# A change to a kernel

A Trainium2 kernel in raw Bass. Each change is traced through the code before it is run; then its result is given, and at the end why.

## The inputs

The reference program's inputs, by name, type and shape:

~~~text
L0_attn_x: float32 [4, 512, 128]
L0_attn_Wq: float32 [128, 128]
L0_attn_Wk: float32 [128, 128]
L0_attn_Wv: float32 [128, 128]
L0_attn_Wg: float32 [128, 128]
L0_attn_Wgk1: float32 [128, 16]
L0_attn_Wgk2: float32 [16, 128]
L0_attn_bgk2: float32 [128]
L0_attn_gamma: float32 [128]
L0_attn_beta: float32 [128]
L0_attn_Wout: float32 [128, 128]
L0_ffn_w1_w: float32 [512, 128]
L0_ffn_w1_s: float32 [512]
L0_ffn_w2_w: float32 [512, 128]
L0_ffn_w2_s: float32 [512]
L0_ffn_h1_w: float32 [512, 512]
L0_ffn_h1_s: float32 [512]
L0_ffn_h2_w: float32 [512, 512]
L0_ffn_h2_s: float32 [512]
L0_ffn_w3_w: float32 [128, 512]
L0_ffn_w3_s: float32 [128]
~~~

## The kernel

This version passes the check below. Parts that the changes do not touch are left out, as marked.

~~~python
from contextlib import ExitStack
import concourse.bass as bass
from concourse import mybir
P = 128
F32 = mybir.dt.float32
F32R = mybir.dt.float32r
ALU = mybir.AluOpType
ACT = mybir.ActivationFunctionType
EPS = 1e-5
GATE_SCALE = 1.0 / 16.0
SILU_SET, GELU_SET = "silu_and_others", "gelu_and_others"
def gla_ffn_kernel(nc, x, Wq, Wk, Wv, Wg, Wgk1, Wgk2, bgk2, gamma, beta, Wout,
                   w1_w, w1_s, w2_w, w2_s, h1_w, h1_s, h2_w, h2_s, w3_w, w3_s, out):
    B, L, HID = x.shape
    RANK = Wgk1.shape[1]
    D_HID = w1_w.shape[0]
    HEADS = 16
    DH = HID // HEADS
    TILES = L // P
    OB = D_HID // P
    assert HID == P and L == 512 and DH == 8 and OB == 4
    with ExitStack() as ctx:
        def sb(name, shape, dt=F32):
            return ctx.enter_context(nc.sbuf_tensor(name, shape, dt))
        def sem(name):
            return ctx.enter_context(nc.semaphore(name))
# ... lines 27 to 31 left out
        x_hi, x_lo, f1_hi, f1_lo, lo_abs = arena(
# ... lines 33 to 41 left out
        rep_f, y = arena(
            "place_y", 4 * ROW, ("rep_f", [P, DH, P], F32, 0), ("y", [P, 4, L], F32, 0))
        x_tok = sb("x_tok", [P, B, TILES, HID])
        proj_raw = sb("proj_raw", [P, 4, HID])
        proj_hi = sb("proj_hi", [P, 5, HID], F32R)
        proj_lo = sb("proj_lo", [P, 5, HID], F32R)
# ... lines 48 to 51 left out
        wout_beta = sb("wout_beta", [P, HID])
        VECS = 4 * OB + 4
        vec_rows = sb("vec_rows", [VECS, P])
        vec_cols = sb("vec_cols", [P, VECS])
        scales = vec_cols[:, 0:4 * OB].rearrange("p (n o) -> p n o", o=OB)
        w3_col, bgk2_col, gamma_col, beta_col = (vec_cols[:, 4 * OB + n:4 * OB + n + 1] for n in range(4))
# ... lines 58 to 61 left out
        w3_hi = sb("w3_hi", [P, OB, HID], F32R)
        w3_lo = sb("w3_lo", [P, OB, HID], F32R)
        ident = sb("ident", [P, P])
        center = sb("center", [P, P])
        rep = sb("rep", [P, DH, P], F32R)
        lo_sums = sb("lo_sums", [P, 4])
        lo_any = sb("lo_any", [P, 4])
        lo_flag = sb("lo_flag", [1, 1], mybir.dt.int32)
        ones = sb("ones", [P, 1])
        half_neg = sb("half_neg", [P, TILES])
        eps = sb("eps", [P, TILES])
        kv_tok = sb("kv_tok", [P, B, TILES, 2 * HID])
# ... lines 74 to 81 stand in the diff
        o_acc = sb("o_acc", [P, L])
        o_stats = sb("o_stats", [P, TILES, 6])
        o_mv = sb("o_mv", [P, TILES, 2])
        o_var = sb("o_var", [P, TILES])
        o_rstd = sb("o_rstd", [P, TILES])
        og = sb("og", [P, L])
# ... lines 88 to 91 left out
        x2 = sb("x2", [P, TILES, HID])
        x2_hi = sb("x2_hi", [P, L], F32R)
        x2_lo = sb("x2_lo", [P, L], F32R)
        SLOTS = 3
        full = sb("full", [P, SLOTS, L])
        e_minus = sb("e_minus", [P, TILES])
        e_shift = sb("e_shift", [P, TILES])
        yT = sb("yT", [P, L])
        e_stats = sb("e_stats", [P, TILES, 6])
        e_mv = sb("e_mv", [P, TILES, 2])
        e_var = sb("e_var", [P, TILES])
        e_rstd = sb("e_rstd", [P, TILES])
# ... lines 104 to 110 stand in the diff
        vecs_ready = sem("vecs_ready")
        wout_loaded = sem("wout_loaded")
        w12_loaded = sem("w12_loaded")
        h1_loaded = sem("h1_loaded")
# ... lines 115 to 117 left out
        consts_ready = sem("consts_ready")
        rep_ready = sem("rep_ready")
        proj_hi_ready = sem("proj_hi_ready")
        proj_lo_ready = sem("proj_lo_ready")
# ... lines 122 to 133 left out
        beta_part_ready = sem("beta_part_ready")
        beta_part_added = sem("beta_part_added")
        xT_ready = sem("xT_ready")
        x_hi_ready = sem("x_hi_ready")
        x_lo_ready = sem("x_lo_ready")
        kv_ready = sem("kv_ready")
        kv_copied = sem("kv_copied")
        z_ready = sem("z_ready")
        q_ready = sem("q_ready")
        g_ready = sem("g_ready")
        q_hi_ready = sem("q_hi_ready")
        q_lo_ready = sem("q_lo_ready")
        silu_g_ready = sem("silu_g_ready")
        z_abs_ready = sem("z_abs_ready")
        z_min_ready = sem("z_min_ready")
        z_exp_ready = sem("z_exp_ready")
        z_ln_ready = sem("z_ln_ready")
        z_log_ready = sem("z_log_ready")
        gate_ready = sem("gate_ready")
        u_ready = sem("u_ready")
# ... lines 154 to 163 left out
        o_rstd_ready = sem("o_rstd_ready")
# ... lines 165 to 167 left out
        x1_ready = sem("x1_ready")
# ... lines 169 to 199 left out
        x_rows = x.rearrange("b (j p) c -> b p j c", p=P)
        out_rows = out.rearrange("b (j p) c -> b p j c", p=P)
        def tile(j):
            return slice(j * P, (j + 1) * P)
# ... lines 204 to 214 left out
        WB = len(weight_banks)
        lo_groups = [(w12_lo[:].rearrange("p n d -> p (n d)"), 2),
                     (h_lo[:, 0].rearrange("p c d -> p (c d)"), 2 + OB),
                     (h_lo[:, 1].rearrange("p c d -> p (c d)"), 2 + 2 * OB),
                     (w3_lo[:].rearrange("p c d -> p (c d)"), WB)]
# ... lines 220 to 226 left out
        def out_bank(layer, o):
            return F[((2 * o + 1) % 4, o, (o + 2) % 4)[layer]]
        def full_block(layer, o):
            if (layer, o) not in ON_POOL:
# ... lines 231 to 242 stand in the diff
                sp.dma_start(vec_rows[n * OB:(n + 1) * OB, :],
                             v.rearrange("(o p) -> o p", p=P)).then_inc(vecs_loaded, 16)
# ... lines 245 to 251 stand in the diff
            sp.dma_start(wout[:], Wout).then_inc(wout_loaded, 16)
            sp.dma_start(h_raw[:, 0], h1_w.rearrange("(o p) c -> p o c", p=P)).then_inc(h1_loaded, 16)
            sp.dma_start(h_raw[:, 1], h2_w.rearrange("(o p) c -> p o c", p=P)).then_inc(h2_loaded, 16)
            sp.dma_start(w3_raw[:], w3_w).then_inc(w3_loaded, 16)
            def store_out(b):
                sp.wait_ge(out_ready, TILES * (b + 1) + 1)
                sp.dma_start(out_rows[b], out_tok[:, b]).then_inc(out_stored, 16)
            with sp.Fori(0, B) as b:
                store_out(b)
            sp.wait_ge(out_stored, 16 * B)
        @block.gpsimd
        def _(pool):
            nc.gpsimd.memset(ident[:], 0.0).then_inc(consts_zero, 1)
            nc.gpsimd.memset(rep_f[:], 0.0).then_inc(consts_zero, 1)
            nc.gpsimd.memset(center[:], -1.0 / P).then_inc(consts_zero, 1)
            pool.wait_ge(consts_zero, 1)
            nc.gpsimd.affine_select(out=ident[:], in_=ident[:], compare_op=ALU.not_equal, fill=1.0, base=0,
                                    pattern=[[-1, P]], channel_multiplier=1).then_inc(consts_ready, 1)
            pool.wait_ge(consts_zero, 2)
            rep_v = rep_f[:].rearrange("p k (h v) -> p k h v", v=DH)
            nc.gpsimd.affine_select(out=rep_v, in_=rep_v, compare_op=ALU.not_equal, fill=1.0, base=0,
                                    pattern=[[-1, DH], [-DH, HEADS], [0, DH]],
                                    channel_multiplier=1).then_inc(consts_ready, 1)
            nc.gpsimd.memset(half_neg[:], -0.5).then_inc(consts_ready, 1)
            nc.gpsimd.memset(eps[:], EPS).then_inc(consts_ready, 1)
            nc.gpsimd.memset(ones[:], 1.0).then_inc(consts_ready, 1)
            pool.wait_ge(consts_zero, 3)
            nc.gpsimd.affine_select(out=center[:], in_=center[:], compare_op=ALU.not_equal, fill=1.0 - 1.0 / P, base=0,
                                    pattern=[[-1, P]], channel_multiplier=1).then_inc(consts_ready, 1)
            pool.wait_ge(consts_ready, 6)
            def outer_products(b, tiles):
                for j in tiles:
                    if j == 0:
                        if not (isinstance(b, int) and b == 0):
                            pool.wait_ge(uT_ready, DH * b)
                    pool.wait_ge(kv_copied, 2 * b + j // 2 + 1)
                    k_b = kv_tok[:, b, j, 0:HID].rearrange("p (h k) -> p k h", k=DH)
                    v_b = kv_tok[:, b, j, HID:2 * HID].rearrange("p (h v) -> p h v", v=DH)
                    nc.gpsimd.tensor_tensor(
# ... lines 291 to 296 stand in the diff
                    if k == 1:
                        if not (isinstance(b, int) and b == 0):
                            pool.wait_ge(oT_ready, b)
                        first = y[:, 0]
                    else:
                        pool.wait_ge(summed, (DH - 1) * b + k - 1)
                        first = o_acc[:]
                    nc.gpsimd.tensor_tensor(o_acc[:], first, y[:, k % 4], ALU.add).then_inc(summed, 1)
# ... lines 305 to 311 left out
            def e_rstd_of(b):
# ... lines 313 to 316 left out
                nc.gpsimd.tensor_tensor(e_shift[:], e_minus[:], e_rstd[:], ALU.mult).then_inc(e_shift_ready, 1)
            def rest(b, layer, o):
# ... lines 319 to 321 left out
                nc.gpsimd.tensor_tensor(lo[:, o], full_block(layer, o), hi[:, o].bitcast(F32),
                                        ALU.subtract).then_inc(pool_rested, 1)
            def first_layer(b, f, follows):
# ... lines 325 to 327 left out
                if follows:
                    sum_over_k(b + 1, (1,))
                if f is not None:
                    e_rstd_of(f)
                if follows:
                    sum_over_k(b + 1, (2,))
            def step(a, f, follows):
                sum_over_k(a, range(3, DH))
                if follows:
                    outer_products(a + 1, (0,))
                o_rstd_of(a)
                if follows:
                    outer_products(a + 1, (1, 2))
                r_rstd_of(a)
# ... lines 342 to 349 stand in the diff
            r_rstd_of(0)
            outer_products(1, (3,))
            first_layer(0, None, True)
            with pool.Fori(0, B - 2) as i:
                step(i + 1, i, True)
            step(B - 1, B - 2, False)
            e_rstd_of(B - 1)
        @block.tensor
        def _(pe):
            def three_passes(ps, wh, wl, mh, ml, start=True, stop=True, before_lo=None):
                nc.tensor.matmul(ps, wh, mh, start=start, stop=False)
                nc.tensor.matmul(ps, wl, mh, start=False, stop=False)
# ... lines 362 to 387 stand in the diff
                    last.then_inc(kv_ready, 1)
# ... lines 389 to 404 stand in the diff
                        pe.wait_ge(q_lo_ready, 1)
                    else:
                        pe.wait_ge(x2_ready, TILES * b)
                        pe.wait_ge(e_sum_ready, b)
                elif k == 1:
                    if isinstance(b, int) and b == 0:
                        pe.wait_ge(kv_copied, 1)
                    else:
                        pe.wait_ge(x2_lo_ready, b)
                else:
                    pe.wait_ge(y_ready, DH * b + k - 1)
                nc.tensor.matmul(A[k % 2][:], rep[:, k], q_hi[:, b], start=True, stop=False)
                nc.tensor.matmul(A[k % 2][:], rep[:, k], q_lo[:, b], start=False, stop=True).then_inc(q_rep_ready, 1)
            def transpose_u(b, k):
                if k == 0:
                    pe.wait_ge(u_ready, TILES * (b + 1))
                    if not (isinstance(b, int) and b == 0):
# ... lines 422 to 428 stand in the diff
                    pe.wait_ge(scanned, DH * b + k - 1)
                for j in range(TILES):
                    last = nc.tensor.transpose(A[2 + k % 2][:, tile(j)], u_tok[:, j, k], ident[:])
                last.then_inc(uT_ready, 1)
            def transpose_o(b):
                pe.wait_ge(summed, (DH - 1) * (b + 1))
                for j in range(TILES):
                    last = nc.tensor.transpose(A[2][:, tile(j)], o_acc[:, tile(j)], ident[:])
                last.then_inc(oT_ready, 1)
            def center_o(b):
                nc.tensor.matmul(A[3][:], center[:], o_acc[:], start=True, stop=True).then_inc(centered, 1)
            def project_beta(b):
# ... lines 441 to 447 stand in the diff
                for j in range(TILES):
                    last = nc.tensor.matmul(A[0][:, tile(j)], og[:, tile(j)], wout[:], start=True, stop=True)
                last.then_inc(r_ready, 1)
            def transpose_x2(b):
                for j in range(TILES):
                    pe.wait_ge(x2_ready, TILES * b + j + 1)
                    last = nc.tensor.transpose(A[1][:, tile(j)], x2[:, j], ident[:])
                last.then_inc(x2T_ready, 1)
# ... lines 456 to 462 left out
            def ffn_in(b, o, with_lo):
# ... lines 464 to 469 left out
                for n, ready in ((0, a_ready), (1, b_ready)):
                    bank = F[(2 * o + n) % 4]
# ... lines 472 to 480 left out
            def ffn_hidden(b, layer, o, with_lo):
                src_hi = hidden[layer - 1][0]
                bank = out_bank(layer, o)
# ... lines 484 to 499 left out
            def ffn_hidden_rest(b, layer, o):
                for c in range(OB):
                    pe.wait_ge(*rested(b, layer - 1, c))
                    last = nc.tensor.matmul(out_bank(layer, o)[:], h_hi[:, layer - 1, c, tile(o)],
                                            hidden[layer - 1][1][:, c], start=False, stop=(c == OB - 1))
                last.then_inc(hid_ready, 1)
            def ffn_out(b, with_lo):
# ... lines 507 to 512 left out
                for c in range(OB):
                    pe.wait_ge(*rested(b, 2, c))
                    last = nc.tensor.matmul(W3_BANK[:], w3_hi[:, c], f1_lo[:, c], start=False, stop=(c == OB - 1))
                last.then_inc(w3_ready, 1)
            def transpose_y(b):
                pe.wait_ge(yT_ready, b + 2)
                for j in range(TILES):
                    last = nc.tensor.transpose(Y_BANK[:, tile(j)], yT[:, tile(j)], ident[:])
                last.then_inc(y_tok_ready, 1)
            def weight_bank(n):
# ... lines 523 to 529 stand in the diff
                    last = nc.tensor.transpose(F[n % 4][:, tile(j)], w, ident[:])
                last.then_inc(wT_ready, 1)
            def count_lo():
                pe.wait_ge(lo_any_ready, 1)
                pe.wait_ge(wT_lo_ready, WB)
                for n in range(len(lo_groups)):
                    last = nc.tensor.matmul(F[3][0:1, 0:1], lo_any[:, n:n + 1], ones[:], start=(n == 0),
                                            stop=(n == len(lo_groups) - 1))
                last.then_inc(lo_count_ready, 1)
# ... lines 539 to 586 left out
            def rows(with_lo):
                first_layer(0, None, with_lo, True)
                with pe.Fori(0, B - 2) as i:
                    step(i + 1, i, with_lo, True)
                step(B - 1, B - 2, with_lo, False)
                for layer in (1, 2):
                    for o in range(OB):
                        ffn_hidden(B - 1, layer, o, with_lo)
                        ffn_hidden_rest(B - 1, layer, o)
                ffn_out(B - 1, with_lo)
                transpose_y(B - 1)
            pe.wait_ge(consts_ready, 1)
# ... lines 599 to 657 stand in the diff
            pe.wait_ge(setup_done, 1)
            pe.wait_ge(lo_flag_ready, 1)
            has_lo = pe.value_load(lo_flag[0:1, 0:1], min_val=0, max_val=1)
            with pe.If(has_lo):
                rows(True)
            with pe.Else():
# ... lines 664 to 697 stand in the diff
            def keep_x2(b):
                act.wait_ge(x2_ready, TILES * (b + 1))
                nc.scalar.copy(x_tok[:, b], x2[:]).then_inc(x2_kept, 1)
            def round_x2(b):
                act.wait_ge(x2T_ready, b + 1)
                if not (isinstance(b, int) and b == 0):
                    act.wait_ge(b_ready, OB * b)
                nc.scalar.copy(x2_hi[:], A[1][:]).then_inc(x2_hi_ready, 1)
            def ffn_silu(b, o):
# ... lines 707 to 711 left out
                nc.scalar.activation(full[:, o % SLOTS], F[(2 * o) % 4][:], ACT.Silu,
                                     scale=scales[:, 0, o:o + 1]).then_inc(silu_a_ready, 1)
            def ffn_round(b, o):
                act.wait_ge(f1_ready, OB * b + o + 1)
                nc.scalar.copy(f1_hi[:, o], full_block(0, o)).then_inc(f1_hi_ready, 1)
            def ffn_gelu(b, layer, o):
# ... lines 718 to 721 left out
                bank = out_bank(layer, o)
                nc.scalar.activation(hidden[layer][0][:, o], bank[:], ACT.Gelu,
                                     scale=scales[:, 1 + layer, o:o + 1]).then_inc(gelu_hi_ready, 1)
                act.wait_ge(gelu_hi_ready, n)
                nc.scalar.activation(full_block(layer, o), bank[:], ACT.Gelu,
                                     scale=scales[:, 1 + layer, o:o + 1]).then_inc(gelu_ready, 1)
# ... lines 728 to 730 left out
            def out_normalise(b):
                act.wait_ge(e_rstd_ready, b + 1)
                act.wait_ge(e_shift_ready, b + 1)
                for j in range(TILES):
                    nc.scalar.activation(out_tok[:, b, j], out_tok[:, b, j], ACT.Identity, scale=e_rstd[:, j:j + 1],
                                         bias=e_shift[:, j:j + 1]).then_inc(out_ready, 1)
# ... lines 737 to 743 left out
            def weight_bank_hi(n):
                act.wait_ge(wT_ready, n + 1)
                nc.scalar.copy(weight_banks[n][1], F[n % 4][:]).then_inc(wT_hi_ready, 1)
            def first_layer(b, f):
# ... lines 748 to 751 left out
                nc.scalar.preload_act_table_set(GELU_SET)
# ... lines 753 to 756 left out
            def step(a, f):
# ... lines 758 to 762 left out
                round_x2(a)
                ffn_gelu(f, 2, 3)
                nc.scalar.preload_act_table_set(SILU_SET)
                scale_y(f)
# ... lines 767 to 810 stand in the diff
            first_layer(0, None)
            with act.Fori(0, B - 2) as i:
                step(i + 1, i)
            step(B - 1, B - 2)
            last_row = B - 1
            for layer in (1, 2):
                for o in range(OB):
                    ffn_gelu(last_row, layer, o)
            scale_y(last_row)
# ... lines 820 to 844 stand in the diff
                if k == 0:
                    dve.wait_ge(gate_ready, b + 1)
                if k >= 2:
                    dve.wait_ge(y_ready, DH * b + k - 1)
                elif not (isinstance(b, int) and b == 0):
                    dve.wait_ge(y_ready, DH * b)
                nc.vector.tensor_tensor_scan(state[:, k % 2], gate[:, b], A[2 + k % 2][:], 0.0,
                                             ALU.mult, ALU.add).then_inc(scanned, 1)
            def read_out(b, k):
                dve.wait_ge(q_rep_ready, DH * b + k + 1)
                dve.wait_ge(scanned, DH * b + k + 1)
                if k >= 4:
                    dve.wait_ge(summed, (DH - 1) * b + max(k - 4, 1))
                elif not (isinstance(b, int) and b == 0):
                    dve.wait_ge(summed, (DH - 1) * b)
                nc.vector.tensor_tensor(y[:, k % 4], A[k % 2][:], state[:, k % 2], ALU.mult).then_inc(y_ready, 1)
            def statistics(b, bank, stats, stats_ready, mv, mv_ready, var, var_ready):
                for j in range(TILES):
                    nc.vector.bn_stats(stats[:, j], bank[:, tile(j)]).then_inc(stats_ready, 1)
# ... lines 864 to 868 left out
                nc.vector.tensor_tensor(var[:], mv[:, :, 1], eps[:], ALU.add).then_inc(var_ready, 1)
            def normalise(dst, dst_ready, bank, mv, rstd):
                for j in range(TILES):
                    nc.vector.tensor_scalar(dst[:, j], bank[:, tile(j)], mv[:, j, 0:1], rstd[:, j:j + 1],
                                            ALU.subtract, ALU.mult).then_inc(dst_ready, 1)
            def o_statistics(b):
                dve.wait_ge(oT_ready, b + 1)
                statistics(b, A[2], o_stats, o_stats_ready, o_mv, o_mv_ready, o_var,
                           o_var_ready)
# ... lines 878 to 886 stand in the diff
                                               ALU.mult).then_inc(gated, 1)
            def add_x(b):
                dve.wait_ge(r_ready, b + 1)
                dve.wait_ge(o_rstd_ready, b + 1)
                for j in range(TILES):
                    nc.vector.scalar_tensor_tensor(A[0][:, tile(j)], A[0][:, tile(j)], o_rstd[:, j:j + 1],
                                                   x_tok[:, b, j], ALU.mult, ALU.add).then_inc(x1_ready, 1)
                dve.wait_ge(x1_ready, TILES * (b + 1))
                statistics(b, A[0], r_stats, r_stats_ready, r_mv, r_mv_ready, r_var,
                           r_var_ready)
            def x2_normalise(b):
                dve.wait_ge(r_rstd_ready, b + 1)
                if not (isinstance(b, int) and b == 0):
                    dve.wait_ge(x2T_ready, b)
                    dve.wait_ge(x2_kept, b)
                normalise(x2, x2_ready, A[0], r_mv, r_rstd)
            def rest_of_x2(b):
                dve.wait_ge(x2_hi_ready, b + 1)
                nc.vector.tensor_tensor(x2_lo[:], A[1][:], x2_hi[:].bitcast(F32), ALU.subtract).then_inc(x2_lo_ready, 1)
            def ffn_product(b, o):
                bank = F[(2 * o + 1) % 4]
                dve.wait_ge(b_ready, OB * b + o + 1)
                dve.wait_ge(silu_a_ready, OB * b + o + 1)
                nc.vector.scalar_tensor_tensor(full_block(0, o), bank[:], scales[:, 1, o:o + 1], full[:, o % SLOTS],
                                               ALU.mult, ALU.mult).then_inc(f1_ready, 1)
            def rest(b, layer, o):
# ... lines 913 to 919 left out
                nc.vector.tensor_tensor(lo[:, o], full_block(layer, o), hi[:, o].bitcast(F32),
                                        ALU.subtract).then_inc(dve_rested, 1)
# ... lines 922 to 938 left out
            def weight_bank_lo(n):
                dve.wait_ge(wT_hi_ready, n + 1)
                _, hi, lo, _ = weight_banks[n]
                nc.vector.tensor_tensor(lo, F[n % 4][:], hi.bitcast(F32), ALU.subtract).then_inc(wT_lo_ready, 1)
# ... lines 943 to 960 left out
            def step(a, f, follows):
# ... lines 962 to 970 left out
                read_out(a, 7)
# ... lines 972 to 974 left out
                o_statistics(a)
                apply_gate(a)
                rest(f, 2, 0)
                add_x(a)
                rest(f, 2, 1)
                x2_normalise(a)
                rest(f, 2, 2)
                rest_of_x2(a)
                if follows:
                    scan(a + 1, 0)
                rest(f, 2, 3)
                if follows:
                    scan(a + 1, 1)
# ... lines 988 to 1048 stand in the diff
            flag_lo()
            dve.sem_inc(setup_done, 1)
            dve.sem_inc(out_ready, 1)
            dve.sem_inc(e_sum_ready, 1)
            dve.sem_inc(yT_ready, 1)
            scan(1, 0)
            scan(1, 1)
            first_layer(0, None, True)
            with dve.Fori(0, B - 2) as i:
                step(i + 1, i, True)
            step(B - 1, B - 2, False)
            last_row = B - 1
# ... lines 1061 to 1083 left out
~~~

## The check

Each version is built for the chip and then run in the instruction-level simulator with its race detector on. The run must end, and the outputs must be finite and agree with the reference within bounds. A version can fail by a data race, a semaphore race, a deadlock, NaN or inf, wrong values, a read of memory that it has not written, or a refusal by the build. The simulator fills memory that was never written with NaN and refuses most reads of bytes that still belong to an earlier tile.

## Change 1, to the kernel above

~~~diff
--- before.py
+++ after.py
@@ -74,8 +74,7 @@
         q_hi = sb("q_hi", [P, B, L], F32R)
         q_lo = sb("q_lo", [P, B, L], F32R)
         silu_g = sb("silu_g", [P, B, L])
-        z_a = sb("z_a", [P, L])
-        z_log = sb("z_log", [P, L])
+        z_a = sb("z_a", [P, 2, L])
         gate = sb("gate", [P, B, L])
         u_tok = sb("u_tok", [P, TILES, DH, P])
         state = sb("state", [P, 2, L])
@@ -104,7 +103,8 @@
         A = [ctx.enter_context(nc.psum_tensor(f"att{i}", [P, L], F32)) for i in range(4)]
         F = [ctx.enter_context(nc.psum_tensor(f"ffn{i}", [P, L], F32)) for i in range(4)]
         x_loaded = [sem(f"x_loaded{b}") for b in range(B)]
-        proj_loaded = sem("proj_loaded")
+        kv_w_loaded = sem("kv_w_loaded")
+        qg_w_loaded = sem("qg_w_loaded")
         gk_loaded = sem("gk_loaded")
         vecs_loaded = sem("vecs_loaded")
         vecs_turned = sem("vecs_turned")
@@ -231,12 +231,18 @@
                 return out_bank(layer, o)[:]
             return full[:, o % SLOTS]
         W3_BANK, Y_BANK = F[2], A[0]
+        X_BANK = (A[0], F[0], F[1], F[2])
+        Z_BANK = (A[3], F[3], F[0], F[1])
+        KV_BANKS = ((A[1], A[2]), (F[3], F[2]), (F[3], F[2]), (F[3], F[2]))
+        Q_BANK = (A[0], F[0], F[0], F[0])
+        G_BANK = (F[1], F[1], F[2], F[3])
+        U_ON_DVE = (2, 3)
         block = ctx.enter_context(nc.Block())
         @block.sync
         def _(sp):
             sp.dma_start(x_tok[:, 0], x_rows[0]).then_inc(x_loaded[0], 16)
-            for n, w in enumerate((Wk, Wv, Wq, Wg)):
-                sp.dma_start(proj_raw[:, n, :], w).then_inc(proj_loaded, 16)
+            for n, w in enumerate((Wk, Wv)):
+                sp.dma_start(proj_raw[:, n, :], w).then_inc(kv_w_loaded, 16)
             sp.dma_start(wgk1[:], Wgk1).then_inc(gk_loaded, 16)
             sp.dma_start(wgk2[:], Wgk2).then_inc(gk_loaded, 16)
             for n, v in enumerate((w1_s, w2_s, h1_s, h2_s)):
@@ -245,7 +251,10 @@
             for n, v in enumerate((w3_s, bgk2, gamma, beta)):
                 sp.dma_start(vec_rows[4 * OB + n:4 * OB + n + 1, :],
                              v.rearrange("(o p) -> o p", p=P)).then_inc(vecs_loaded, 16)
-            for b in range(1, B):
+            sp.dma_start(x_tok[:, 1], x_rows[1]).then_inc(x_loaded[1], 16)
+            for n, w in enumerate((Wq, Wg)):
+                sp.dma_start(proj_raw[:, 2 + n, :], w).then_inc(qg_w_loaded, 16)
+            for b in range(2, B):
                 sp.dma_start(x_tok[:, b], x_rows[b]).then_inc(x_loaded[b], 16)
             for n, w in enumerate((w1_w, w2_w)):
                 sp.dma_start(w12_raw[:, n], w.rearrange("(o p) c -> p o c", p=P)).then_inc(w12_loaded, 16)
@@ -291,6 +300,10 @@
                         u_tok[:, j].rearrange("p k (h v) -> p k h v", v=DH),
                         v_b.unsqueeze(1).to_broadcast([P, DH, HEADS, DH]),
                         k_b.unsqueeze(3).to_broadcast([P, DH, HEADS, DH]), ALU.mult).then_inc(u_ready, 1)
+            def log_gate(b):
+                pool.wait_ge(z_min_ready, b + 1)
+                pool.wait_ge(z_ln_ready, b + 1)
+                nc.gpsimd.tensor_tensor(gate[:, b], gate[:, b], z_a[:, b % 2], ALU.subtract).then_inc(z_log_ready, 1)
             def sum_over_k(b, ks):
                 for k in ks:
                     pool.wait_ge(y_ready, DH * b + k + 1)
@@ -342,8 +355,14 @@
                 if follows:
                     outer_products(a + 1, (3,))
                 first_layer(a, f, follows)
-            outer_products(0, range(TILES))
-            sum_over_k(0, range(1, DH))
+            outer_products(0, [j for j in range(TILES) if j not in U_ON_DVE])
+            log_gate(0)
+            log_gate(1)
+            sum_over_k(0, (1,))
+            log_gate(2)
+            sum_over_k(0, (2, 3))
+            log_gate(3)
+            sum_over_k(0, range(4, DH))
             outer_products(1, (0,))
             o_rstd_of(0)
             outer_products(1, (1, 2))
@@ -362,26 +381,26 @@
                 if before_lo is not None:
                     pe.wait_ge(*before_lo)
                 return nc.tensor.matmul(ps, wh, ml, start=False, stop=stop)
-            def front_banks(b):
-                return A if b == 0 else F
             def transpose_x(b):
                 pe.wait_ge(x_loaded[b], 16)
-                if b >= 2:
-                    pe.wait_ge(q_lo_ready, b)
-                for j in range(TILES):
-                    last = nc.tensor.transpose(front_banks(b)[0][:, tile(j)], x_tok[:, b, j, :], ident[:])
+                for j in range(TILES):
+                    last = nc.tensor.transpose(X_BANK[b][:, tile(j)], x_tok[:, b, j, :], ident[:])
                 last.then_inc(xT_ready, 1)
             def project_kv(b):
-                pe.wait_ge(x_hi_ready, b + 1)
-                pe.wait_ge(x_lo_ready, b + 1)
+                if b == 0:
+                    pe.wait_ge(x_hi_ready, 1)
+                    pe.wait_ge(x_lo_ready, 1)
+                    pe.wait_ge(proj_lo_ready, 1)
                 kv_h = proj_hi[:, 0:2, :].rearrange("p n c -> p (n c)")
                 kv_l = proj_lo[:, 0:2, :].rearrange("p n c -> p (n c)")
                 for pair in range(2):
-                    if b >= 2:
+                    if b == 1:
+                        pe.wait_ge(*((z_min_ready, 2), (x_lo_ready, 4))[pair])
+                    elif b >= 2:
                         pe.wait_ge(kv_copied, 2 * (b - 1) + pair + 1)
                     for half in range(2):
                         t = tile(2 * pair + half)
-                        ps = front_banks(b)[1 + pair][:, half * 2 * HID:(half + 1) * 2 * HID]
+                        ps = KV_BANKS[b][pair][:, half * 2 * HID:(half + 1) * 2 * HID]
                         nc.tensor.matmul(ps, x_hi[:, b, t], kv_h, start=True, stop=False)
                         nc.tensor.matmul(ps, x_hi[:, b, t], kv_l, start=False, stop=False)
                         last = nc.tensor.matmul(ps, x_lo[:, b, t], kv_h, start=False, stop=True)
@@ -389,16 +408,19 @@
             def project(b, n, bank, ready):
                 three_passes(bank[:], proj_hi[:, n], proj_lo[:, n], x_hi[:, b], x_lo[:, b]).then_inc(ready, 1)
             def project_z(b):
-                if b == 0:
-                    pe.wait_ge(proj_lo_ready, 2)
-                if b >= 2:
-                    pe.wait_ge(z_log_ready, b)
-                project(b, 4, front_banks(b)[3], z_ready)
+                pe.wait_ge(proj_lo_ready, 2)
+                pe.wait_ge(x_lo_ready, b + 1)
+                project(b, 4, Z_BANK[b], z_ready)
             def project_q(b):
-                project(b, 2, front_banks(b)[0], q_ready)
+                pe.wait_ge(proj_lo_ready, 3)
+                if b == 1:
+                    pe.wait_ge(z_min_ready, 3)
+                elif b >= 2:
+                    pe.wait_ge(q_lo_ready, b)
+                project(b, 2, Q_BANK[b], q_ready)
             def project_g(b):
-                pe.wait_ge(*((q_lo_ready, B), (kv_copied, 2 * B - 1), (kv_copied, 2 * B), (z_log_ready, B))[b])
-                project(b, 3, F[b], g_ready)
+                pe.wait_ge(*((z_min_ready, 4), (beta_part_added, 1), (kv_copied, 2 * B), (kv_copied, 2 * B - 1))[b])
+                project(b, 3, G_BANK[b], g_ready)
             def replicate_q(b, k):
                 if k == 0:
                     if isinstance(b, int) and b == 0:
@@ -422,7 +444,7 @@
                         pe.wait_ge(o_stats_ready, TILES * b)
                 elif k == 1:
                     if isinstance(b, int) and b == 0:
-                        pe.wait_ge(z_log_ready, 1)
+                        pe.wait_ge(z_min_ready, 1)
                     else:
                         pe.wait_ge(gated, b)
                 else:
@@ -441,7 +463,7 @@
                 pe.wait_ge(silu_g_ready, b + 1)
                 pe.wait_ge(wout_beta_ready, 1)
                 for j in range(TILES):
-                    last = nc.tensor.matmul(F[b][:, tile(j)], silu_g[:, b, tile(j)], wout_beta[:], start=True, stop=True)
+                    last = nc.tensor.matmul(G_BANK[b][:, tile(j)], silu_g[:, b, tile(j)], wout_beta[:], start=True, stop=True)
                 last.then_inc(beta_part_ready, 1)
             def project_out(b):
                 pe.wait_ge(gated, b + 1)
@@ -523,7 +545,7 @@
                 blocks, _, _, loaded = weight_banks[n]
                 pe.wait_ge(*loaded)
                 if n < 4:
-                    pe.wait_ge(beta_part_added, n + 1)
+                    pe.wait_ge(*((q_lo_ready, B), (beta_part_added, 2), (beta_part_added, 3), (beta_part_added, 4))[n])
                 else:
                     pe.wait_ge(wT_lo_ready, n - 3)
                 for j, w in enumerate(blocks):
@@ -599,59 +621,51 @@
             transpose_x(0)
             pe.wait_ge(gk_loaded, 32)
             nc.tensor.transpose(A[3][0:RANK, 0:P], wgk1[:], ident[:]).then_inc(gk1T_ready, 1)
-            pe.wait_ge(vecs_loaded, 16 * 8)
-            nc.tensor.transpose(A[1][:, 0:VECS], vec_rows[:], ident[0:VECS, 0:VECS]).then_inc(vecs_turned, 1)
+            project_kv(0)
             pe.wait_ge(gk1T_copied, 1)
             nc.tensor.matmul(A[3][:, P:2 * P], wgk1T[:], wgk2[:], start=True, stop=True).then_inc(gk12_ready, 1)
-            pe.wait_ge(vecs_ready, 1)
-            pe.wait_ge(proj_lo_ready, 1)
-            project_kv(0)
-            project_q(0)
+            pe.wait_ge(vecs_loaded, 16 * 8)
+            nc.tensor.transpose(F[3][:, 0:VECS], vec_rows[:], ident[0:VECS, 0:VECS]).then_inc(vecs_turned, 1)
             project_z(0)
             transpose_x(1)
+            pe.wait_ge(vecs_ready, 1)
+            project_q(0)
+            project_z(1)
+            transpose_x(2)
+            transpose_u(0, 0)
+            transpose_u(0, 1)
             pe.wait_ge(rep_ready, 1)
             replicate_q(0, 0)
             replicate_q(0, 1)
-            project_kv(1)
-            project_z(1)
-            project_q(1)
-            transpose_u(0, 0)
-            transpose_u(0, 1)
-            transpose_x(2)
-            project_kv(2)
             project_z(2)
-            project_q(2)
-            for k in (2, 3):
+            transpose_x(3)
+            for k in range(2, DH):
                 transpose_u(0, k)
                 replicate_q(0, k)
-            transpose_x(3)
-            project_kv(3)
-            project_z(3)
-            project_q(3)
-            for k in (4, 5, 6):
-                transpose_u(0, k)
-                replicate_q(0, k)
-            for b in range(B):
-                project_g(b)
-            transpose_u(0, 7)
-            replicate_q(0, 7)
-            for b in range(B):
-                project_beta(b)
-            weight_bank(0)
-            weight_bank(1)
+                if k == 3:
+                    project_z(3)
+                elif k == 4:
+                    project_kv(1)
+                elif k == 5:
+                    project_q(1)
+                elif k == 6:
+                    project_g(0)
+            project_kv(2)
             transpose_o(0)
             center_o(0)
-            weight_bank(2)
-            weight_bank(3)
-            weight_bank(4)
+            project_beta(0)
+            project_q(2)
             project_out(0)
-            weight_bank(5)
-            weight_bank(6)
-            weight_bank(7)
+            project_kv(3)
+            project_q(3)
+            for b in range(1, B):
+                project_g(b)
+            weight_bank(0)
+            for b in range(1, B):
+                project_beta(b)
             transpose_x2(0)
-            weight_bank(8)
-            weight_bank(9)
-            weight_bank(10)
+            for n in range(1, WB):
+                weight_bank(n)
             count_lo()
             transpose_u(1, 0)
             transpose_u(1, 1)
@@ -664,34 +678,33 @@
                 rows(False)
         @block.scalar
         def _(act):
-            def front_banks(b):
-                return A if b == 0 else F
             def round_x(b):
                 act.wait_ge(xT_ready, b + 1)
-                nc.scalar.copy(x_hi[:, b], front_banks(b)[0][:]).then_inc(x_hi_ready, 1)
+                nc.scalar.copy(x_hi[:, b], X_BANK[b][:]).then_inc(x_hi_ready, 1)
             def copy_kv(b):
                 for pair in range(2):
                     act.wait_ge(kv_ready, 2 * b + pair + 1)
                     nc.scalar.copy(kv_tok[:, b, 2 * pair:2 * pair + 2, :].rearrange("p j c -> p (j c)"),
-                                   front_banks(b)[1 + pair][:]).then_inc(kv_copied, 1)
+                                   KV_BANKS[b][pair][:]).then_inc(kv_copied, 1)
             def round_q(b):
                 act.wait_ge(q_ready, b + 1)
-                nc.scalar.copy(q_hi[:, b], front_banks(b)[0][:]).then_inc(q_hi_ready, 1)
+                nc.scalar.copy(q_hi[:, b], Q_BANK[b][:]).then_inc(q_hi_ready, 1)
             def log_part(b):
                 act.wait_ge(z_ready, b + 1)
-                if b >= 1:
-                    act.wait_ge(z_log_ready, b)
-                nc.scalar.activation(z_a[:], front_banks(b)[3][:], ACT.Abs, bias=bgk2_col).then_inc(z_abs_ready, 1)
+                if b >= 2:
+                    act.wait_ge(z_log_ready, b - 1)
+                z = z_a[:, b % 2]
+                nc.scalar.activation(z, Z_BANK[b][:], ACT.Abs, bias=bgk2_col).then_inc(z_abs_ready, 1)
                 act.wait_ge(z_abs_ready, b + 1)
-                nc.scalar.activation(z_a[:], z_a[:], ACT.Exp, scale=-1.0).then_inc(z_exp_ready, 1)
+                nc.scalar.activation(z, z, ACT.Exp, scale=-1.0).then_inc(z_exp_ready, 1)
                 act.wait_ge(z_exp_ready, b + 1)
-                nc.scalar.activation(z_a[:], z_a[:], ACT.Ln, bias=1.0).then_inc(z_ln_ready, 1)
+                nc.scalar.activation(z, z, ACT.Ln, bias=1.0).then_inc(z_ln_ready, 1)
             def gates(b):
                 act.wait_ge(z_log_ready, b + 1)
-                nc.scalar.activation(gate[:, b], z_log[:], ACT.Exp, scale=GATE_SCALE).then_inc(gate_ready, 1)
+                nc.scalar.activation(gate[:, b], gate[:, b], ACT.Exp, scale=GATE_SCALE).then_inc(gate_ready, 1)
             def silu_of_g(b):
                 act.wait_ge(g_ready, b + 1)
-                nc.scalar.activation(silu_g[:, b], F[b][:], ACT.Silu).then_inc(silu_g_ready, 1)
+                nc.scalar.activation(silu_g[:, b], G_BANK[b][:], ACT.Silu).then_inc(silu_g_ready, 1)
             def fold_beta():
                 act.wait_ge(wout_loaded, 16)
                 nc.scalar.activation(wout_beta[:], wout[:], ACT.Identity, scale=beta_col).then_inc(wout_beta_ready, 1)
@@ -767,44 +780,47 @@
                 first_layer(a, f)
             nc.scalar.preload_act_table_set("natural_log_exp_and_others")
             round_x(0)
-            act.wait_ge(proj_loaded, 64)
-            nc.scalar.copy(proj_hi[:, 0:4], proj_raw[:]).then_inc(proj_hi_ready, 1)
+            act.wait_ge(kv_w_loaded, 32)
+            nc.scalar.copy(proj_hi[:, 0:2], proj_raw[:, 0:2]).then_inc(proj_hi_ready, 1)
             act.wait_ge(gk1T_ready, 1)
             nc.scalar.copy(wgk1T[:], A[3][0:RANK, 0:P]).then_inc(gk1T_copied, 1)
-            act.wait_ge(vecs_turned, 1)
-            nc.scalar.copy(vec_cols[:], A[1][:, 0:VECS]).then_inc(vecs_ready, 1)
+            act.wait_ge(consts_ready, 2)
+            nc.scalar.copy(rep[:], rep_f[:]).then_inc(rep_ready, 1)
+            copy_kv(0)
             act.wait_ge(gk12_ready, 1)
             nc.scalar.copy(proj_hi[:, 4], A[3][:, P:2 * P]).then_inc(proj_hi_ready, 1)
-            copy_kv(0)
-            round_q(0)
+            act.wait_ge(vecs_turned, 1)
+            nc.scalar.copy(vec_cols[:], F[3][:, 0:VECS]).then_inc(vecs_ready, 1)
             act.wait_ge(vecs_ready, 1)
             log_part(0)
+            act.wait_ge(qg_w_loaded, 32)
+            nc.scalar.copy(proj_hi[:, 2:4], proj_raw[:, 2:4]).then_inc(proj_hi_ready, 1)
             round_x(1)
-            act.wait_ge(consts_ready, 2)
-            nc.scalar.copy(rep[:], rep_f[:]).then_inc(rep_ready, 1)
             gates(0)
+            round_q(0)
+            log_part(1)
+            round_x(2)
+            gates(1)
+            log_part(2)
+            round_x(3)
+            gates(2)
+            log_part(3)
+            copy_kv(1)
+            gates(3)
+            nc.scalar.preload_act_table_set(SILU_SET)
+            fold_beta()
+            round_q(1)
+            silu_of_g(0)
+            copy_kv(2)
+            round_q(2)
+            copy_kv(3)
+            round_q(3)
             for b in range(1, B):
-                copy_kv(b)
-                log_part(b)
-                round_q(b)
-                gates(b)
-                if b + 1 < B:
-                    round_x(b + 1)
-            fold_beta()
-            for b in range(B):
                 silu_of_g(b)
             weight_bank_hi(0)
-            weight_bank_hi(1)
-            weight_bank_hi(2)
-            weight_bank_hi(3)
-            weight_bank_hi(4)
-            weight_bank_hi(5)
-            weight_bank_hi(6)
-            weight_bank_hi(7)
             round_x2(0)
-            weight_bank_hi(8)
-            weight_bank_hi(9)
-            weight_bank_hi(10)
+            for n in range(1, WB):
+                weight_bank_hi(n)
             act.wait_ge(g_ready, B)
             for n in range(len(lo_groups)):
                 sum_lo(n)
@@ -820,25 +836,25 @@
             out_normalise(last_row)
         @block.vector
         def _(dve):
-            def front_banks(b):
-                return A if b == 0 else F
             def rest_of_x(b):
                 dve.wait_ge(x_hi_ready, b + 1)
-                nc.vector.tensor_tensor(x_lo[:, b], front_banks(b)[0][:], x_hi[:, b].bitcast(F32),
+                nc.vector.tensor_tensor(x_lo[:, b], X_BANK[b][:], x_hi[:, b].bitcast(F32),
                                         ALU.subtract).then_inc(x_lo_ready, 1)
+            def outer_product(j):
+                dve.wait_ge(kv_copied, j // 2 + 1)
+                k_b = kv_tok[:, 0, j, 0:HID].rearrange("p (h k) -> p k h", k=DH)
+                v_b = kv_tok[:, 0, j, HID:2 * HID].rearrange("p (h v) -> p h v", v=DH)
+                nc.vector.tensor_tensor(
+                    u_tok[:, j].rearrange("p k (h v) -> p k h v", v=DH),
+                    v_b.unsqueeze(1).to_broadcast([P, DH, HEADS, DH]),
+                    k_b.unsqueeze(3).to_broadcast([P, DH, HEADS, DH]), ALU.mult).then_inc(u_ready, 1)
             def min_z(b):
-                bank = front_banks(b)[3]
                 dve.wait_ge(z_abs_ready, b + 1)
-                nc.vector.tensor_scalar(bank[:], bank[:], bgk2_col, 0.0, ALU.add, ALU.min).then_inc(z_min_ready, 1)
-            def log_gate(b):
-                dve.wait_ge(z_min_ready, b + 1)
-                dve.wait_ge(z_ln_ready, b + 1)
-                if b >= 1:
-                    dve.wait_ge(gate_ready, b)
-                nc.vector.tensor_tensor(z_log[:], front_banks(b)[3][:], z_a[:], ALU.subtract).then_inc(z_log_ready, 1)
+                nc.vector.tensor_scalar(gate[:, b], Z_BANK[b][:], bgk2_col, 0.0, ALU.add,
+                                        ALU.min).then_inc(z_min_ready, 1)
             def rest_of_q(b):
                 dve.wait_ge(q_hi_ready, b + 1)
-                nc.vector.tensor_tensor(q_lo[:, b], front_banks(b)[0][:], q_hi[:, b].bitcast(F32),
+                nc.vector.tensor_tensor(q_lo[:, b], Q_BANK[b][:], q_hi[:, b].bitcast(F32),
                                         ALU.subtract).then_inc(q_lo_ready, 1)
             def scan(b, k):
                 dve.wait_ge(uT_ready, DH * b + k + 1)
@@ -878,9 +894,11 @@
             def add_beta_part(b):
                 dve.wait_ge(beta_part_ready, b + 1)
                 row = x_tok[:, b].rearrange("p j c -> p (j c)")
-                nc.vector.tensor_tensor(row, F[b][:], row, ALU.add).then_inc(beta_part_added, 1)
+                nc.vector.tensor_tensor(row, G_BANK[b][:], row, ALU.add).then_inc(beta_part_added, 1)
             def apply_gate(b):
                 dve.wait_ge(centered, b + 1)
+                if isinstance(b, int) and b == 0:
+                    dve.wait_ge(silu_g_ready, 1)
                 if not (isinstance(b, int) and b == 0):
                     dve.wait_ge(r_ready, b)
                 nc.vector.scalar_tensor_tensor(og[:], A[3][:], gamma_col, silu_g[:, b], ALU.mult,
@@ -988,61 +1006,55 @@
                 first_layer(a, f, follows)
             rest_of_x(0)
             dve.wait_ge(proj_hi_ready, 1)
-            nc.vector.tensor_tensor(proj_lo[:, 0:4], proj_raw[:], proj_hi[:, 0:4].bitcast(F32),
+            nc.vector.tensor_tensor(proj_lo[:, 0:2], proj_raw[:, 0:2], proj_hi[:, 0:2].bitcast(F32),
                                     ALU.subtract).then_inc(proj_lo_ready, 1)
             dve.wait_ge(proj_hi_ready, 2)
             nc.vector.tensor_tensor(proj_lo[:, 4], A[3][:, P:2 * P], proj_hi[:, 4].bitcast(F32),
                                     ALU.subtract).then_inc(proj_lo_ready, 1)
-            rest_of_q(0)
+            outer_product(U_ON_DVE[0])
             dve.wait_ge(vecs_ready, 1)
             min_z(0)
+            outer_product(U_ON_DVE[1])
+            dve.wait_ge(proj_hi_ready, 3)
+            nc.vector.tensor_tensor(proj_lo[:, 2:4], proj_raw[:, 2:4], proj_hi[:, 2:4].bitcast(F32),
+                                    ALU.subtract).then_inc(proj_lo_ready, 1)
             rest_of_x(1)
-            log_gate(0)
+            rest_of_q(0)
+            scan(0, 0)
             min_z(1)
-            rest_of_q(1)
-            log_gate(1)
-            scan(0, 0)
-            rest_of_x(2)
             scan(0, 1)
             read_out(0, 0)
+            rest_of_x(2)
+            read_out(0, 1)
+            scan(0, 2)
             min_z(2)
+            read_out(0, 2)
+            scan(0, 3)
+            rest_of_x(3)
+            read_out(0, 3)
+            scan(0, 4)
+            min_z(3)
+            read_out(0, 4)
+            scan(0, 5)
+            read_out(0, 5)
+            scan(0, 6)
+            rest_of_q(1)
+            read_out(0, 6)
+            scan(0, 7)
+            read_out(0, 7)
+            o_statistics(0)
+            apply_gate(0)
+            add_beta_part(0)
             rest_of_q(2)
-            scan(0, 2)
-            read_out(0, 1)
-            log_gate(2)
-            rest_of_x(3)
-            scan(0, 3)
-            read_out(0, 2)
-            min_z(3)
+            add_x(0)
             rest_of_q(3)
-            scan(0, 4)
-            read_out(0, 3)
-            log_gate(3)
-            scan(0, 5)
-            read_out(0, 4)
-            scan(0, 6)
-            read_out(0, 5)
-            scan(0, 7)
-            read_out(0, 6)
-            read_out(0, 7)
-            for b in range(B):
+            x2_normalise(0)
+            weight_bank_lo(0)
+            for b in range(1, B):
                 add_beta_part(b)
-            weight_bank_lo(0)
-            weight_bank_lo(1)
-            o_statistics(0)
-            weight_bank_lo(2)
-            weight_bank_lo(3)
-            apply_gate(0)
-            weight_bank_lo(4)
-            add_x(0)
-            weight_bank_lo(5)
-            weight_bank_lo(6)
-            x2_normalise(0)
-            weight_bank_lo(7)
             rest_of_x2(0)
-            weight_bank_lo(8)
-            weight_bank_lo(9)
-            weight_bank_lo(10)
+            for n in range(1, WB):
+                weight_bank_lo(n)
             dve.wait_ge(wT_lo_ready, WB)
             dve.wait_ge(lo_summed, len(lo_groups))
             nc.vector.tensor_scalar(lo_any[:], lo_sums[:], 0.0, 1.0, ALU.not_equal, ALU.mult).then_inc(lo_any_ready, 1)
~~~

### Trace

1. The diff, hunk by hunk.
   - `z_a` becomes [P, 2, L] and `z_log` goes.
   - `proj_loaded` splits into `kv_w_loaded` and `qg_w_loaded`.
   - Bank tables `X_BANK`, `Z_BANK`, `KV_BANKS`, `Q_BANK`, `G_BANK` replace `front_banks`, and the DMA order shifts.
   - Pool takes `log_gate` (on `gate`, `z_a`). Pool does tiles 0 and 1 of row 0's outer products.
   - PE: new waits in `project_kv/z/q/g`, `transpose_u`, `weight_bank`, and a new setup order.
   - ACT: parity `z_a`, in-place `gates`, new order.
   - DVE: `outer_product` for tiles 2 and 3, `min_z` into `gate`, a `silu_g_ready` wait in `apply_gate`, new order.

2. DMA counts. Two loads into `kv_w_loaded` give 32 and ACT waits 32. `qg_w_loaded` likewise gives 32. `proj_hi_ready` runs 0:2 → 1, slot 4 → 2, 2:4 → 3, and `proj_lo_ready` follows the same order. `project_kv(0)` waits 1, `project_z` 2, `project_q` 3, so every operand is written before its first read.

3. `z_a` and `gate`. Could ACT overwrite `z_a[:, 0]` for b=2 while Pool reads it? Abs(2) waits `z_log_ready` ≥ 1, which is `log_gate(0)`. b=3 waits 2. `gate[:, b]` goes DVE `z_min_ready` → Pool → `z_log_ready` → ACT → `gate_ready` → scan. Pool's operands are all in SBUF, so the rule in the Trainium skill's PSUM page against GpSimd in PSUM is kept.

4. `u_ready` is raised by two engines. Can 4 be reached without all four tiles of row 0? The next increments are row 1's, and `outer_products(1, (0,))` waits `uT_ready` ≥ 8, which needs `transpose_u(0, ·)`, which needs `u_ready` ≥ 4. Exactly the four row 0 increments meet the wait.

5. A banks.
   - A[3]: gk1T, gk12, then z(0) behind `proj_lo_ready` 2; `transpose_u(0, 1)` waits `z_min_ready` 1, and `min_z(0)` waited for Abs.
   - A[2]: KV pair 1 is copied before `u_ready` 4, since the DVE tiles wait `kv_copied` 2.
   - A[1]: `replicate_q(0, 1)` waits `kv_copied` 1.
   - A[0]: x(0) is read by `x_lo_ready` 1, and q(0) by `q_lo_ready` 1.
   All ordered.

6. F banks.
   - F[3]: vecs; z(1) after `vecs_ready`; kv(1) pair 0 after `z_min_ready` 2; kv(2) at `kv_copied` 3; kv(3) at 5; g(3) at 7; weight bank 3 at `beta_part_added` 4.
   - F[2]: x(3); kv(1) pair 1 after `x_lo_ready` 4; then 4 and 6; g(2) at 8; weight bank 2 at 3.
   - F[0]: x(1); z(2) after `x_lo_ready` 3; q(1) after `z_min_ready` 3; q(2), q(3) after `q_lo_ready` 2, 3; weight bank 0 at 4.
   - F[1]: x(2); z(3) after `x_lo_ready` 4; g(0) after `z_min_ready` 4; g(1) after `beta_part_added` 1; weight bank 1 at 2.
   No bank is overwritten early.

7. Does the new order hang? PE z(2) needs `x_lo_ready` 3, from DVE after `read_out(0, 0)`, whose `q_rep_ready` 1 precedes z(2) on PE. z(3) needs `rest_of_x(3)`, which follows `scan(0, 3)`; its transpose precedes z(3). `rest_of_q(1)` needs ACT `gates(3)`, hence `log_gate(3)`, hence y_ready 4 and `z_min_ready` 4, both earlier on DVE. ACT `copy_kv(1)` needs kv(1), which PE issues after k=4. `read_out(0, 4)` needs `summed` 1, and Pool's `log_gate(1)` ahead of it needs `z_min_ready` 2, from `min_z(1)` earlier on DVE, and `z_ln_ready` 2, from ACT's `log_part(1)`. `o_rstd_of(0)` sits behind `kv_copied` 3. No cycle appears.

8. Arenas. `rep_f` shares with `y`: `read_out(0, 0)` waits `q_rep_ready` 1, behind PE's `rep_ready`. `lo_abs` shares with `x_hi`: ACT still waits `g_ready` B, and g(3) is the last PE reader. The other arena lines are left out.

9. Removed orderings. `x_tok[:, 0]` is rewritten by DVE `add_beta_part(0)`: `nc.vector.tensor_tensor(row, G_BANK[b][:], row, ALU.add).then_inc(beta_part_added, 1)`. It is read by DVE in `add_x(0)`: `x_tok[:, b, j], ALU.mult, ALU.add`. What orders them? `add_x` waits only `r_ready` 1 and `o_rstd_ready` 1. Before the change, PE ran `weight_bank(0..3)`, waiting `beta_part_added` 1 to 4, ahead of `project_out(0)`, so `r_ready` 1 implied the additions had landed.

10. The new PE order is `project_beta(0)`, `project_q(2)`, `project_out(0)`, `project_kv(3)`, `project_q(3)`, `project_g(1)`. The first wait on `beta_part_added` is in `project_g(1)`, after `r_ready` 1 is raised. `project_out(0)` waits `gated` 1, raised by `apply_gate(0)`, which stands before `add_beta_part(0)` on DVE. `project_q(2)` waits `q_lo_ready` 2, from `rest_of_q(1)`, earlier still.

11. Do the other DVE waits between the two help? Between them stands `rest_of_q(2)`, waiting `q_hi_ready` 3 from ACT `round_q(2)`, which waits `q_ready` 3 from PE. That chain starts before the addition and never touches `beta_part_added`. `o_rstd_ready` 1 comes from Pool out of `o_var_ready` 1 (its exact line is left out), raised by `o_statistics(0)` before the addition. No printed path carries the completion of `add_beta_part(0)` back to DVE.

12. Does DVE queue order suffice? The Trainium skill's VectorE page states that the drain does not make a same-engine read-after-write safe and that a semaphore is needed, though it also measures that one intervening DVE op removes the stale read on silicon. The kernel itself waits for such pairs everywhere: `dve.wait_ge(scanned, ...)` before `read_out`, and `dve.wait_ge(x1_ready, ...)` before the statistics. `rest_of_q(2)` might hide stale values on a chip, but it gives no ordering edge. The pair is unordered on every schedule.

13. Rows 1 to 3 close: weight banks 1 to 3 wait `beta_part_added` up to 4, ahead of `setup_done`. `silu_g[:, 0]` closes by the added wait in `apply_gate`.

14. Weighing: banks, counts and progress hold. The one fault is the write and read of `x_tok[:, 0]` on DVE with nothing between them that proves completion. The race detector should report it at `add_x(0)`, and values would probably be right otherwise. The forecast is a data race.

Verdict before the run: it fails with a data race (chance of passing: 12 in 100).

### Result

The version failed with a data race.

~~~text
RaceCondition: Single-core race (core 0)
READ(x_tok) without proper synchronization with prior op WRITE(x_tok) which is DVE instruction #42, but this READ is only synchronized with DVE instructions through #41.
Prior Instruction I-3057 : DVE TensorTensor wait:S[beta_part_ready]>=1 out=[dt.float32@x_tok_set:[[2048, 128], [1, 512]]] in=[dt.float32@ffn1_set:[[512, 128], [1, 512]], dt.float32@x_tok_set:[[2048, 128], [1, 512]]] op=AluOpType.add  update:S[beta_part_added]++1
Current Instruction I-3062 : DVE TensorScalarPtr wait:S[o_rstd_ready]>=1 out=[dt.float32@att0_set:[[512, 128], [1, 128]]] in=[dt.float32@att0_set:[[512, 128], [1, 128]], dt.float32@o_rstd_set:[[4, 128], [1, 1]], dt.float32@x_tok_set:[[2048, 128], [1, 128]]] op0=AluOpType.mult reverse0=False op1=AluOpType.add reverse1=False apply_transpose=False is_tensor_scalar_addr=False is_scalar_tensor_tensor=True is_tensor_tensor_scan=False negate_second_output=False  update:S[x1_ready]++1
~~~

## Trying a fix

Steps 9 to 12 found this fault. DVE #42, I-3057, is `add_beta_part(0)` writing `x_tok[:, 0]`; I-3062 is the first read in `add_x(0)`, covered only through #41. Its waits `r_ready` and `o_rstd_ready` prove nothing about that write, so it needs `beta_part_added` 1.

~~~diff
--- before.py
+++ after.py
@@ -1047,4 +1047,5 @@
             add_beta_part(0)
             rest_of_q(2)
+            dve.wait_ge(beta_part_added, 1)
             add_x(0)
             rest_of_q(3)
~~~

`beta_part_added` reaches 1 when `add_beta_part(0)` completes, so the wait covers #42 before any read in `add_x(0)`. The addition stands earlier on DVE, and its `beta_part_ready` does not depend on `add_x(0)`, so no deadlock appears. The increments of rows 1 to 3 come after the wait on the same queue and cannot race with it. The remaining risk is a second fault in left-out lines or later setup; a pass is likely. Chance of passing: 90 in 100.

The patched version passed the check.

The pass confirms that the wait gives `x_tok[:, 0]` its missing order in the simulator; the patched version was not run on a chip. The patch cures the fault and keeps the new order. What it gives up is that DVE may not issue `add_x(0)` before the addition completes, which the read needs in any case. The same wait inside `add_x`, for row 0 alone, would also do.

## Why change 1 failed

The deciding rule is that DVE queue order does not complete a same-engine read-after-write. It comes from the message and from the Trainium skill's VectorE page. Before the change, PE's `weight_bank(0)` to `weight_bank(3)` waited for the additions ahead of `project_out(0)`, and so protected the read.

On a chip. Harm is unclear and not run: an intervening DVE op stands between the two accesses, yet the page still treats a semaphore as needed.

The trace in hindsight. The forecast was right. Steps 9 to 12 decided it, and they hold. Step 8 left the other arenas to left-out lines, and step 11 took the source of `o_rstd_ready` from a left-out line; the message's "through #41" settles that this wait does not cover the addition. The patched version, with only the wait added, settles the doubts of steps 4 to 8 for the simulator alone.

To carry over. When producers on one engine are reordered around another engine's waits, check each same-engine write and later read of a buffer whose ordering came only through that other engine's semaphore. A DVE instruction standing between the two is not an ordering edge for the checker.
